# A change to a kernel

A Trainium2 kernel in Tile. Each change is traced through the code before it is run; then its result is given, and at the end why.

## The inputs

The reference program's inputs, by name, type and shape:

~~~text
L0_attn_x: float32 [16, 256, 128]
L0_attn_Wq: float32 [1024, 128]
L0_attn_Wk: float32 [256, 128]
L0_attn_Wv: float32 [256, 128]
L0_attn_Wo: float32 [128, 1024]
L0_attn_qA: float32 [8, 128]
L0_attn_qB: float32 [1024, 8]
L0_attn_kA: float32 [8, 128]
L0_attn_kB: float32 [256, 8]
L0_attn_vA: float32 [8, 128]
L0_attn_vB: float32 [256, 8]
L0_attn_oA: float32 [8, 1024]
L0_attn_oB: float32 [128, 8]
L0_ffn_router_w: float32 [8, 128]
L0_ffn_router_b: float32 [8]
L0_ffn_lang_w: float32 [4, 128]
L0_ffn_lang_b: float32 [4]
L0_ffn_w1: float32 [8, 128, 512]
L0_ffn_b1: float32 [8, 512]
L0_ffn_w2: float32 [8, 512, 128]
L0_ffn_b2: float32 [8, 128]
L1_attn_W_qkv: float32 [128, 384]
L1_attn_b_qkv: float32 [384]
L1_attn_W_out: float32 [128, 128]
L1_attn_b_out: float32 [128]
L1_ffn_gw: float32 [128, 32]
L1_ffn_gb: float32 [32]
L1_ffn_w1: float32 [32, 128, 64]
L1_ffn_b1: float32 [32, 64]
L1_ffn_w3: float32 [32, 128, 64]
L1_ffn_b3: float32 [32, 64]
L1_ffn_w2: float32 [32, 64, 128]
L1_ffn_b2: float32 [32, 128]
L1_ffn_sw1: float32 [128, 128]
L1_ffn_sb1: float32 [128]
L1_ffn_sw3: float32 [128, 128]
L1_ffn_sb3: float32 [128]
L1_ffn_sw2: float32 [128, 128]
L1_ffn_sb2: float32 [128]
~~~

## The kernel

This version passes the check below.

~~~python
import math
from contextlib import ExitStack
import concourse.bass as bass
import concourse.tile as tile
from concourse import mybir
from concourse.ap import dram_disjoint_views
from concourse._compat import with_exitstack
F32 = mybir.dt.float32
F32R = mybir.dt.float32r
BF16 = mybir.dt.bfloat16
I32 = mybir.dt.int32
U32 = mybir.dt.uint32
AF = mybir.ActivationFunctionType
ALU = mybir.AluOpType
AX = mybir.AxisListType
PSUM = bass.MemoryType.PSUM
DRAM = bass.MemoryType.DRAM
SP = mybir.EngineType.SP
P = 128
NB = 16
NT = 32
T = NT * P
D = 128
EPS = 1e-5
HQ, HKV, HD = 16, 4, 64
E0, K0, F0, SL0 = 8, 2, 512, 256
S0 = T * K0 // SL0 + E0
R0 = T + SL0
W0 = 2 * F0 + 4 + D
H1, D1 = 16, 8
E1, K1, F1, SL1 = 32, 4, 64, 128
S1 = T * K1 // SL1 + E1
R1 = T + SL1
W1 = 4 * F1 + 1
def bc(ap, shape):
    return ap.to_broadcast(shape)
class Plan:
    def __init__(self):
        self.acts = []
    def at(self, t, fn, *args):
        self.acts.append((t, len(self.acts), fn, args))
    def steps(self, t, dt, gen, n):
        for k in range(n - 1):
            self.at(t + k * dt, next, gen, None)
        self.at(t + (n - 1) * dt, lambda: list(gen))
    def run(self):
        for _, _, fn, args in sorted(self.acts, key=lambda z: z[:2]):
            fn(*args)
@with_exitstack
def mk_kernel(ctx, tc, a, out, stop=None):
    nc = tc.nc
    V, A, G, PE = nc.vector, nc.scalar, nc.gpsimd, nc.tensor
    const = ctx.enter_context(tc.tile_pool(name="const", bufs=1))
    ps = ctx.enter_context(tc.tile_pool(name="ps", bufs=6, space=PSUM))
    psa = ctx.enter_context(tc.tile_pool(name="psa", bufs=2, space=PSUM))
    class _Small:
        pool = None
        def tile(self, *args, **kw):
            return self.pool.tile(*args, **kw)
    small = _Small()
    def small_pool(c, name):
        small.pool = c.enter_context(tc.tile_pool(name=name, bufs=3))
    def bank(tag, shape):
        if tag == "av":
            t = psa.tile([P, 512], F32, tag="av", name="av")
        else:
            t = ps.tile([P, 512], F32, tag="b", name="b")
        n = 1
        for s in shape:
            n *= s
        v = t[:, :n]
        if len(shape) == 2:
            v = v.rearrange("p (a b) -> p a b", a=shape[0])
        elif len(shape) == 3:
            v = v.rearrange("p (a b c) -> p a b c", a=shape[0], b=shape[1])
        return v
    def load(name, shape, src, eng=None, dt=F32):
        t = const.tile(shape, dt, name=name, tag=name)
        (eng or nc.sync).dma_start(t, src)
        return t
    ident = load("ident", [P, P], a["c_ident"])
    x_sb = const.tile([P, NT, D], F32, name="x_sb")
    xin = a["x"].rearrange("(t p) d -> p t d", p=P)
    for c in range(8):
        nc.sync.dma_start(x_sb[:, 4 * c : 4 * c + 4, :], xin[:, 4 * c : 4 * c + 4, :])
    upper = const.tile([P, P], BF16, name="upper")
    ones = const.tile([P, P], BF16, name="ones")
    V.memset(ones, 1.0)
    half = const.tile([P, 8], F32, name="half")
    V.memset(half, -0.5)
    iota = load("iota", [P, 40], a["c_iota"])
    V.tensor_copy(upper, load("upf", [P, P], a["c_upper"]))
    zero = const.tile([P, SL0 // P * D], F32, name="zero")
    V.memset(zero, 0.0)
    def ln_stats(src):
        st = small.tile([P, 2, 6], F32, name="st")
        mv = small.tile([P, 2, 2], F32, name="mv")
        rs = small.tile([P, 2], F32, name="rs")
        for i in range(2):
            V.bn_stats(st[:, i, :], src[:, i, :])
            V.bn_aggr(mv[:, i, :], st[:, i, :])
        G.tensor_scalar(rs, mv[:, :, 1], EPS, None, ALU.add)
        G.tensor_tensor(rs, rs, half[:, 0:2], ALU.pow)
        return mv, rs
    def ln_apply(src, mv, rs, tag, pool):
        h = pool.tile([P, 2, D], F32, name=tag, tag=tag)
        for i in range(2):
            V.tensor_scalar(h[:, i, :], src[:, i, :], mv[:, i, 0:1], rs[:, i : i + 1],
                            ALU.subtract, ALU.mult)
        return h
    def transpose2(h, tag):
        pt = bank(tag, [2, P])
        for i in range(2):
            PE.transpose(pt[:, i, :], h[:, i, :], ident)
        return pt
    def split_T(h, pool, tag):
        pt = transpose2(h, "m")
        hi = pool.tile([P, 2, P], F32R, name=tag + "h", tag=tag + "h")
        lo = pool.tile([P, 2, P], F32R, name=tag + "l", tag=tag + "l")
        A.copy(hi, pt)
        V.tensor_tensor(lo, pt, hi.bitcast(F32), ALU.subtract)
        return hi, lo
    def split(pool, w, shape, name):
        hi = pool.tile(shape, F32R, name=name + "_h", tag=name + "_h")
        lo = pool.tile(shape, F32R, name=name + "_l", tag=name + "_l")
        A.copy(hi, w)
        V.tensor_tensor(lo, w, hi.bitcast(F32), ALU.subtract)
        return hi, lo
    def route_common(Ek, Kk, ix, carry, tabs, b, h, views, sfx):
        pos_all, posf_all, ixf_all = tabs
        ixf = ixf_all[:, 2 * b : 2 * b + 2, :]
        V.tensor_copy(ixf, ix[:, :, 0:Kk])
        oh = small.tile([P, 2, Kk, Ek], F32, name="oh" + sfx)
        for i in range(2):
            V.tensor_tensor(oh[:, i], bc(iota[:, None, 0:Ek], [P, Kk, Ek]),
                            bc(ixf[:, i, :, None], [P, Kk, Ek]), ALU.is_equal)
        mk = small.tile([P, 2, Ek], BF16, name="mk" + sfx)
        if Kk == 2:
            V.tensor_tensor(mk, oh[:, :, 0, :], oh[:, :, 1, :], ALU.add)
        else:
            with nc.allow_low_precision("0/1 counts are exact in bfloat16"):
                V.tensor_reduce(mk, oh.rearrange("p i k e -> p i e k"), AX.X, ALU.add)
        yield
        rk = bank("m", [3, Ek])
        PE.matmul(rk[:, 0, :], upper, mk[:, 0, :], start=True, stop=True)
        PE.matmul(rk[:, 1, :], upper, mk[:, 1, :], start=True, stop=False)
        PE.matmul(rk[:, 1, :], ones, mk[:, 0, :], start=False, stop=True)
        PE.matmul(rk[:, 2, :], ones, mk[:, 0, :], start=True, stop=False)
        PE.matmul(rk[:, 2, :], ones, mk[:, 1, :], start=False, stop=True)
        yield
        pf = small.tile([P, 2, Ek], F32, name="pf" + sfx)
        V.tensor_tensor(pf, rk[:, 0:2, :], bc(carry[:, None, :], [P, 2, Ek]), ALU.add)
        V.tensor_tensor(carry, rk[:, 2, :], carry, ALU.add)
        pm = small.tile([P, 2, Kk, Ek], F32, name="pm" + sfx)
        for i in range(2):
            V.tensor_tensor(pm[:, i], oh[:, i], bc(pf[:, i, None, :], [P, Kk, Ek]), ALU.mult)
        pr = posf_all[:, 2 * b : 2 * b + 2, :]
        V.tensor_reduce(pr, pm, AX.X, ALU.add)
        V.tensor_copy(pos_all[:, 2 * b : 2 * b + 2, :], pr)
        for i in range(2):
            for k in range(Kk):
                yield
                n = (2 * b + i) * Kk + k
                G.indirect_dma_start(
                    out=views[n],
                    out_offset=bass.IndirectOffsetOnAxis(
                        ap=pos_all[:, 2 * b + i, k : k + 1], axis=0),
                    in_=h[:, i, :], in_offset=None)
    def slot_table(Ek, Rk, SLk, Sk, carry, basev, views, nv0, sfx):
        sh = int(math.log2(SLk))
        ng = (Sk + P - 1) // P
        cur = small.tile([1, Ek], I32, name="cur" + sfx)
        V.tensor_copy(cur, carry[0:1, :])
        _, tails = nc.values_load_multi_w_load_instructions(
            cur[0:1, :], engines=[SP], min_val=0, max_val=Ek * Rk - SLk,
            skip_runtime_bounds_check_because="counts are at most the token count")
        for e, v in enumerate(tails):
            nc.sync.dma_start(
                views[nv0 + e][bass.ds(v, SLk), :].rearrange("(p i) d -> p (i d)", p=P),
                zero[:, : SLk // P * D])
        cnt = small.tile([P, Ek], F32, name="cnt" + sfx)
        V.tensor_tensor(cnt, carry, basev, ALU.subtract)
        V.tensor_scalar(cnt, cnt, float(SLk - 1), None, ALU.add)
        ci = small.tile([P, Ek], I32, name="ci" + sfx)
        V.tensor_copy(ci, cnt)
        V.tensor_scalar(ci, ci, sh, None, ALU.arith_shift_right)
        nt = small.tile([P, Ek], F32, name="nt" + sfx)
        V.tensor_copy(nt, ci)
        cum = small.tile([P, Ek], F32, name="cum" + sfx)
        one = small.tile([P, Ek], F32, name="one" + sfx)
        V.memset(one, 1.0)
        V.tensor_tensor_scan(cum, one, nt, 0.0, ALU.mult, ALU.add)
        dl = small.tile([P, Ek], F32, name="dl" + sfx)
        V.tensor_tensor(dl, cum, nt, ALU.subtract)
        V.scalar_tensor_tensor(dl, dl, float(SLk), basev, ALU.mult, ALU.subtract)
        tab = small.tile([P, ng, 2], F32, name="tab" + sfx)
        cmp = small.tile([P, ng, Ek], F32, name="cmp" + sfx)
        prod = small.tile([P, ng, Ek], F32, name="prod" + sfx)
        ev = small.tile([P, ng], F32, name="ev" + sfx)
        jv = small.tile([P, ng], F32, name="jv" + sfx)
        va = small.tile([P, ng], F32, name="va" + sfx)
        sv = iota[:, 32 : 32 + ng]
        for g in range(ng):
            V.tensor_scalar(cmp[:, g, :], cum, sv[:, g : g + 1], None, ALU.is_le)
        V.tensor_tensor(prod, cmp, bc(nt[:, None, :], [P, ng, Ek]), ALU.mult)
        V.tensor_reduce(ev, cmp, AX.X, ALU.add)
        V.tensor_reduce(jv, prod, AX.X, ALU.add)
        V.tensor_tensor(jv, sv, jv, ALU.subtract)
        V.tensor_scalar(va, ev, float(Ek), float(SLk), ALU.is_lt, ALU.mult)
        V.tensor_tensor(jv, jv, va, ALU.mult)
        V.scalar_tensor_tensor(tab[:, :, 0], ev, float(Rk), jv, ALU.mult, ALU.add)
        V.tensor_scalar(tab[:, :, 1], ev, float(Ek - 1), None, ALU.min)
        tp = bank("m", [ng, 128])
        for g in range(ng):
            PE.transpose(tp[0:2, g, :], tab[:, g, :], ident)
        ti = small.tile([2, ng * P], I32, name="ti" + sfx)
        V.tensor_copy(ti, tp[0:2].rearrange("p a b -> p (a b)"))
        t1 = small.tile([1, ng * P], I32, name="tr" + sfx)
        nc.sync.dma_start(t1, ti[1:2, :])
        return [ti[0:1, :], t1], dl
    def y_positions(Ek, Kk, tabs, dl, sfx):
        pos_all, posf_all, ixf_all = tabs
        CH = 256 // Ek
        for c in range(NT * Kk // CH):
            sl = lambda t: t.rearrange("p t k -> p (t k)")[:, c * CH : (c + 1) * CH]
            oh = small.tile([P, CH, Ek], F32, name="yo" + sfx)
            V.tensor_tensor(oh, bc(iota[:, None, 0:Ek], [P, CH, Ek]),
                            bc(sl(ixf_all)[:, :, None], [P, CH, Ek]), ALU.is_equal)
            V.tensor_tensor(oh, oh, bc(dl[:, None, :], [P, CH, Ek]), ALU.mult)
            ad = small.tile([P, CH], F32, name="ya" + sfx)
            V.tensor_reduce(ad, oh, AX.X, ALU.add)
            V.tensor_tensor(sl(pos_all), sl(posf_all), ad, ALU.add)
    def slot_regs(rows, s, n, lim):
        vals = []
        for r, t in enumerate(rows):
            _, v = nc.values_load_multi_w_load_instructions(
                t[0:1, s : s + n], engines=[SP], min_val=0, max_val=lim[r],
                skip_runtime_bounds_check_because="slot tables are bounded by construction")
            vals.append(v)
        return vals
    xb0 = nc.dram_tensor("xb0", [E0 * R0 + SL0, D], F32, kind="Internal").ap()
    yb0 = nc.dram_tensor("yb0", [S0 * SL0, D], F32, kind="Internal").ap()
    xv0 = dram_disjoint_views(xb0, NT * K0 + E0 + 1)
    base0 = load("base0", [P, E0], a["c_base0"])
    carry0 = load("carry0", [P, E0], a["c_base0"])
    pos0 = const.tile([P, NT, K0], I32, name="pos0")
    posf0 = const.tile([P, NT, K0], F32, name="posf0")
    ixf0 = const.tile([P, NT, K0], F32, name="ixf0")
    tabs0 = (pos0, posf0, ixf0)
    wgt0 = const.tile([P, NT, K0], F32, name="wgt0")
    nc.sync.dma_start(
        xv0[NT * K0 + E0][E0 * R0 : E0 * R0 + SL0, :].rearrange("(p i) d -> p (i d)", p=P), zero)
    with ExitStack() as c0:
        wp = c0.enter_context(tc.tile_pool(name="w0", bufs=1))
        wqh = wp.tile([P, HQ * HD], F32R, name="wqh")
        wql = wp.tile([P, HQ * HD], F32R, name="wql")
        wkvh = wp.tile([P, 512], F32R, name="wkvh")
        wkvl = wp.tile([P, 512], F32R, name="wkvl")
        wo = wp.tile([P, 8, D], F32, name="wo")
        with tc.tile_pool(name="prep", bufs=1) as pp:
            def lt(name, shape, src):
                t = pp.tile(shape, F32, name=name, tag=name)
                nc.sync.dma_start(t, src)
                return t
            wq = lt("wq", [P, 1024], a["wqT"])
            wkv = lt("wkv", [P, 512], a["wkvT"])
            wo_in = lt("wo_in", [P, 8, D], a["woT"])
            qa = lt("qa", [8, P], a["qA"])
            ka = lt("ka", [8, P], a["kA"])
            va_ = lt("va_", [8, P], a["vA"])
            oa = lt("oa", [8, 1024], a["oA"])
            qb = lt("qb", [8, 1024], a["qBT"])
            kb = lt("kb", [8, 256], a["kBT"])
            vb = lt("vb", [8, 256], a["vBT"])
            ob = lt("ob", [8, P], a["oBT"])
            for c in range(2):
                lp = bank("m", [512])
                PE.matmul(lp, qa, qb[:, c * 512 : (c + 1) * 512], start=True, stop=True)
                sl = wq[:, c * 512 : (c + 1) * 512]
                V.scalar_tensor_tensor(sl, lp, 2.0, sl, ALU.mult, ALU.add)
            lp = bank("m", [512])
            PE.matmul(lp[:, 0:256], ka, kb, start=True, stop=True)
            PE.matmul(lp[:, 256:512], va_, vb, start=True, stop=True)
            V.scalar_tensor_tensor(wkv, lp, 2.0, wkv, ALU.mult, ALU.add)
            for c in range(2):
                lp = bank("m", [4, P])
                for j in range(4):
                    jj = 4 * c + j
                    PE.matmul(lp[:, j, :], oa[:, jj * P : (jj + 1) * P], ob, start=True, stop=True)
                V.scalar_tensor_tensor(wo[:, 4 * c : 4 * c + 4, :], lp, 2.0,
                                       wo_in[:, 4 * c : 4 * c + 4, :], ALU.mult, ALU.add)
            A.copy(wqh, wq)
            V.tensor_tensor(wql, wq, wqh.bitcast(F32), ALU.subtract)
            A.copy(wkvh, wkv)
            V.tensor_tensor(wkvl, wkv, wkvh.bitcast(F32), ALU.subtract)
        wk = c0.enter_context(tc.tile_pool(name="wk0", bufs=2))
        w3 = c0.enter_context(tc.tile_pool(name="wk03", bufs=3))
        small_pool(c0, "sm0")
        def ld(name, shape, src):
            t = wp.tile(shape, F32, name=name, tag=name)
            nc.sync.dma_start(t, src)
            return t
        cq = ld("cq", [P, 2, HD], a["c_cq"])
        sq = ld("sq", [P, 2, HD], a["c_sq"])
        ck = ld("ck", [P, 2, HD], a["c_ck"])
        sk = ld("sk", [P, 2, HD], a["c_sk"])
        rw = ld("rw", [P, 12], a["rw"])
        rb = ld("rb", [P, 12], a["rb"])
        rdd = [nc.dram_tensor(f"rdd{i}", [4, 256], F32, kind="Internal").ap() for i in range(4)]
        pl = Plan()
        def rope(src, nh, ct, st, i, key):
            t1 = wk.tile([P, nh, HD], F32, name="t1", tag="t1" + key)
            t2 = wk.tile([P, nh, HD], F32, name="t2", tag="t2" + key)
            V.tensor_tensor(t1, src, bc(ct[:, i, None, :], [P, nh, HD]), ALU.mult)
            V.tensor_tensor(t2[:, :, 0:32], src[:, :, 32:64],
                            bc(st[:, i, None, 0:32], [P, nh, 32]), ALU.mult)
            V.tensor_tensor(t2[:, :, 32:64], src[:, :, 0:32],
                            bc(st[:, i, None, 32:64], [P, nh, 32]), ALU.mult)
            return t1, t2
        def proj(hi, lo, i, wh, wl, c0_, n):
            pq = bank("m", [n])
            cs = slice(c0_, c0_ + n)
            PE.matmul(pq, hi[:, i, :], wh[:, cs], start=True, stop=False)
            PE.matmul(pq, lo[:, i, :], wh[:, cs], start=False, stop=False)
            PE.matmul(pq, hi[:, i, :], wl[:, cs], start=False, stop=True)
            return pq
        def plan_qkv(b):
            t0 = HQ * b
            r = {}
            xb = x_sb[:, 2 * b : 2 * b + 2, :]
            def stats():
                r["mv"], r["rs"] = ln_stats(xb)
            def norm():
                r["h"] = ln_apply(xb, r["mv"], r["rs"], "h", wk)
            def tr():
                r["hi"], r["lo"] = split_T(r["h"], wk, "hT")
                r["V"] = w3.tile([P, 2, 256], F32, name="VT", tag="VT")
            pl.at(t0 - 18.6, stats)
            pl.at(t0 - 17.6, norm)
            pl.at(t0 - 17.1, tr)
            def kv(i):
                pk = proj(r["hi"], r["lo"], i, wkvh, wkvl, 0, 512)
                A.copy(r["V"][:, i, :], pk[:, 256:512])
                r["kt", i] = rope(pk[:, 0:256].rearrange("p (h d) -> p h d", h=HKV),
                                  HKV, ck, sk, i, "k")
            def kadd(i):
                t1, t2 = r["kt", i]
                G.tensor_tensor(t1, t1, t2, ALU.add)
                kh = wk.tile([P, HKV, 2, HD], F32, name="kh", tag="kh")
                r["k", 0, i] = kh
            def khi(i):
                kb_ = bc(r["kt", i][0][:, :, None, :], [P, HKV, 2, HD])
                A.copy(r["k", 0, i].bitcast(F32R), kb_)
            def klo(i):
                kb_ = bc(r["kt", i][0][:, :, None, :], [P, HKV, 2, HD])
                kl = wk.tile([P, HKV, 2, HD], F32, name="kl", tag="kl")
                G.tensor_tensor(kl, kb_, r["k", 0, i], ALU.subtract)
                r["k", 1, i] = kl
            def ktr(w, c):
                if c == 0:
                    nm_ = "KL" if w else "KH"
                    r[nm_] = wk.tile([P, HKV, 256], F32R, name=nm_, tag=nm_)
                dst = r["KL"] if w else r["KH"]
                pt = bank("m", [2, 2, P])
                for hh in range(2):
                    for i in range(2):
                        PE.transpose(pt[:, hh, i, :], r["k", w, i][:, 2 * c + hh, :, :]
                                     .rearrange("p a b -> p (a b)"), ident)
                A.copy(dst[:, 2 * c : 2 * c + 2, :], pt.rearrange("p a b c -> p a (b c)"))
            for i in range(2):
                t = t0 - 15.6 + i
                pl.at(t, kv, i)
                pl.at(t + 0.8, kadd, i)
                pl.at(t + 1.7, khi, i)
                pl.at(t + 2.2, klo, i)
            for n, (w, c) in enumerate(((0, 0), (0, 1), (1, 0), (1, 1))):
                pl.at(t0 - 11.1 + n, ktr, w, c)
            def q(c, i):
                pq = proj(r["hi"], r["lo"], i, wqh, wql, c * 512, 512)
                r["qt", i] = rope(pq.rearrange("p (h d) -> p h d", h=8), 8, cq, sq, i, f"q{i}")
                r["q", i] = wk.tile([P, 8, 2, HD], F32, name="qs", tag=f"qs{i}")
            def qadd(c, i):
                t1, t2 = r["qt", i]
                G.tensor_tensor(r["q", i][:, :, 0, :].bitcast(F32R), t1, t2, ALU.add)
            def qsub(c, i):
                t1, t2 = r["qt", i]
                G.tensor_tensor(t1, t1, r["q", i][:, :, 0, :], ALU.subtract)
            def qlo(c, i):
                t1, t2 = r["qt", i]
                G.tensor_tensor(r["q", i][:, :, 1, :], t1, t2, ALU.add)
            def qtr(c, d):
                if c == 0 and d == 0:
                    r["T1"] = wk.tile([P, HQ, 256], F32R, name="T1", tag="T1")
                pt = bank("m", [2, 2, P])
                for hh in range(2):
                    for i in range(2):
                        PE.transpose(pt[:, hh, i, :], r["q", i][:, 2 * d + hh, :, :]
                                     .rearrange("p a b -> p (a b)"), ident)
                h0 = 8 * c + 2 * d
                A.copy(r["T1"][:, h0 : h0 + 2, :], pt.rearrange("p a b c -> p a (b c)"))
            for c, tq in ((0, -13.6), (1, -7.6)):
                for i in range(2):
                    t = t0 + tq + i
                    pl.at(t, q, c, i)
                    pl.at(t + 0.8, qadd, c, i)
                    pl.at(t + 1.5, qsub, c, i)
                    pl.at(t + 2.2, qlo, c, i)
                for d in range(4):
                    pl.at(t0 + tq + 4.0 + 0.5 * d, qtr, c, d)
            return r
        def plan_heads(b, r):
            t0 = HQ * b
            def sc(h):
                if h == 0:
                    r["ao"] = wk.tile([P, 8, 256], F32, name="ao", tag="ao")
                g = h // 4
                if h % 4 == 0:
                    r["den", g] = small.tile([P, 2, 4], F32, name="den")
                sp = bank("s", [2, 256])
                for i in range(2):
                    lh = r["T1"][:, h, i * P : (i + 1) * P]
                    PE.matmul(sp[:, i, :], lh, r["KH"][:, g, :], start=True, stop=False)
                    PE.matmul(sp[:, i, :], lh, r["KL"][:, g, :], start=False, stop=True)
                r["s", h] = sp
            def mx(h):
                nm = small.tile([P, 2], F32, name="nm")
                V.tensor_reduce(nm, r["s", h], AX.X, ALU.max, negate=True)
                r["nm", h] = nm
            def ex(h):
                pr = w3.tile([P, 2, 256], F32, name="pr", tag="pr")
                den = r["den", h // 4]
                for i in range(2):
                    A.activation(pr[:, i, :], r["s", h][:, i, :], AF.Exp,
                                 bias=r["nm", h][:, i : i + 1],
                                 accum_out=den[:, i, h % 4 : h % 4 + 1])
                r["p", h] = pr
            def trp(h):
                tp = bank("t", [2, 256])
                for kt in range(2):
                    for i in range(2):
                        PE.transpose(tp[:, kt, i * P : (i + 1) * P],
                                     r["p", h][:, i, kt * P : (kt + 1) * P], ident)
                r["tp", h] = tp
            def cp(h):
                pt = w3.tile([P, 2, 256], F32, name="pt", tag="pt", bufs=4)
                if h % 2 == 0:
                    V.tensor_copy(pt, r["tp", h])
                else:
                    A.copy(pt, r["tp", h])
                r["pt", h] = pt
            def avm(h):
                g, j = h // 4, (h % 4) // 2
                if j == 0:
                    r["av", g] = bank("av", [2, 256])
                for kt in range(2):
                    for e in range(2):
                        PE.matmul(r["av", g][64 * e : 64 * e + 64, j, :],
                                  r["V"][:, kt, g * HD : (g + 1) * HD],
                                  r["pt", h - 1 + e][:, kt, :], start=(kt == 0), stop=(kt == 1))
            def rcp(g):
                rd = small.tile([P, 2, 4], F32, name="rd")
                V.reciprocal(rd, r["den", g])
                r["rd", g] = rd
            def rtr(g):
                rt = bank("m", [256])
                for i in range(2):
                    PE.transpose(rt[0:4, i * P : (i + 1) * P], r["rd", g][:, i, :], ident)
                r4 = small.tile([4, 256], F32, name="r4")
                A.copy(r4, rt[0:4, :])
                dv = rdd[(b * HKV + g) % 4]
                nc.sync.dma_start(dv, r4)
                bcn = w3.tile([P, 2, 256], F32, name="bcn", tag="bcn")
                for s in range(2):
                    nc.sync.dma_start(bcn[64 * s : 64 * s + 64, :, :],
                                      bass.AP(dv.tensor, dv.offset + s * 256,
                                              [[0, 64], [512, 2], [1, 256]]))
                r["bcn", g] = bcn
            def nrm(g):
                V.tensor_tensor(r["ao"][:, 2 * g : 2 * g + 2, :], r["av", g], r["bcn", g],
                                ALU.mult)
            for h in range(HQ):
                n = t0 + h
                pl.at(n, sc, h)
                pl.at(n + 0.45, mx, h)
                pl.at(n + 0.9, ex, h)
                pl.at(n + 2.2, trp, h)
                pl.at(n + 2.5, cp, h)
                if h % 2 == 1:
                    pl.at(n + 3.7, avm, h)
            for g in range(HKV):
                n = t0 + 4 * g + 3
                pl.at(n + 1.6, rcp, g)
                pl.at(n + 2.3, rtr, g)
                pl.at(n + 6.0, nrm, g)
            def outp(i):
                if i == 0:
                    r["po"] = bank("m", [2, D])
                for j in range(8):
                    PE.matmul(r["po"][:, i, :], r["ao"][:, j, i * P : (i + 1) * P], wo[:, j, :],
                              start=(j == 0), stop=(j == 7))
            def res():
                xb = x_sb[:, 2 * b : 2 * b + 2, :]
                V.tensor_tensor(xb, r["po"], xb, ALU.add)
            pl.at(t0 + 21.6, outp, 0)
            pl.at(t0 + 22.1, outp, 1)
            pl.at(t0 + 22.6, res)
            pl.steps(t0 + 23.6, 0.8, route0(b), 12)
        def route0(b):
            xb = x_sb[:, 2 * b : 2 * b + 2, :]
            mv, rs = ln_stats(xb)
            yield
            h = ln_apply(xb, mv, rs, "h2", w3)
            yield
            pt = transpose2(h, "m")
            hT = wk.tile([P, 2, P], F32, name="h2T", tag="h2T")
            A.copy(hT, pt)
            yield
            lg = bank("m", [2, 12])
            for i in range(2):
                PE.matmul(lg[:, i, :], hT[:, i, :], rw, start=True, stop=True)
            L = small.tile([P, 2, 12], F32, name="L")
            V.tensor_tensor(L, lg, bc(rb[:, None, :], [P, 2, 12]), ALU.add)
            m4 = small.tile([P, 2], F32, name="m4")
            V.tensor_reduce(m4, L[:, :, 8:12], AX.X, ALU.max, negate=True)
            e4 = small.tile([P, 2, 4], F32, name="e4")
            V.tensor_tensor(e4, L[:, :, 8:12], bc(m4[:, :, None], [P, 2, 4]), ALU.add)
            yield
            A.activation(e4, e4, AF.Exp)
            yield
            s4 = small.tile([P, 2], F32, name="s4")
            V.tensor_reduce(s4, e4, AX.X, ALU.add)
            V.reciprocal(s4, s4)
            lp5 = small.tile([P, 2, 5], F32, name="lp5")
            V.memset(lp5[:, :, 4:5], 0.0)
            V.tensor_tensor(lp5[:, :, 0:4], e4, bc(s4[:, :, None], [P, 2, 4]), ALU.mult)
            ew = small.tile([P, 2, 4], F32, name="ew")
            V.tensor_tensor(ew, lp5[:, :, 0:4], lp5[:, :, 1:5], ALU.add)
            L2 = small.tile([P, 2, 8], F32, name="L2")
            for q in range(2):
                V.scalar_tensor_tensor(L2[:, :, 4 * q : 4 * q + 4], ew, 0.1,
                                       L[:, :, 4 * q : 4 * q + 4], ALU.mult, ALU.add)
            m8 = small.tile([P, 2], F32, name="m8")
            V.tensor_reduce(m8, L2, AX.X, ALU.max, negate=True)
            e8 = small.tile([P, 2, 8], F32, name="e8")
            V.tensor_tensor(e8, L2, bc(m8[:, :, None], [P, 2, 8]), ALU.add)
            yield
            A.activation(e8, e8, AF.Exp)
            yield
            s8 = small.tile([P, 2], F32, name="s8")
            V.tensor_reduce(s8, e8, AX.X, ALU.add)
            V.reciprocal(s8, s8)
            V.tensor_tensor(e8, e8, bc(s8[:, :, None], [P, 2, 8]), ALU.mult)
            v8 = small.tile([P, 2, 8], F32, name="v8")
            ix = small.tile([P, 2, 8], U32, name="ix")
            for i in range(2):
                V.max(v8[:, i, :], e8[:, i, :])
                V.max_index(ix[:, i, :], v8[:, i, :], e8[:, i, :])
            sw = small.tile([P, 2], F32, name="sw")
            V.tensor_tensor(sw, v8[:, :, 0], v8[:, :, 1], ALU.add)
            V.reciprocal(sw, sw)
            V.tensor_tensor(wgt0[:, 2 * b : 2 * b + 2, :], v8[:, :, 0:2],
                            bc(sw[:, :, None], [P, 2, 2]), ALU.mult)
            yield from route_common(E0, K0, ix, carry0, tabs0, b, h, xv0, "0")
        for b in range(NB):
            plan_heads(b, plan_qkv(b))
        with tc.manual_schedule():
            pl.run()
        if stop == "a0":
            nc.sync.dma_start(out.rearrange("(t p) d -> p t d", p=P), x_sb)
            return
    with ExitStack() as c0:
        small_pool(c0, "sm0b")
        rows0, dl0 = slot_table(E0, R0, SL0, S0, carry0, base0, xv0, NT * K0, "0")
        y_positions(E0, K0, tabs0, dl0, "0")
        wr = c0.enter_context(tc.tile_pool(name="wr0", bufs=3))
        wk = c0.enter_context(tc.tile_pool(name="f0", bufs=2))
        GRP = 8
        for s in range(S0):
            if s % GRP == 0:
                xr, er = slot_regs(rows0, s, GRP, (E0 * R0, E0 - 1))
            j = s % GRP
            xg = wr.tile([P, 2, D], F32, name="xg")
            nc.sync.dma_start(xg, xb0[bass.ds(xr[j], SL0), :].rearrange("(p i) d -> p i d", p=P))
            wt = wr.tile([P, W0], F32, name="wt")
            nc.sync.dma_start(wt, a["rec0"][bass.ds(er[j], 1), :, :].rearrange("a p f -> p (a f)"))
            w1h, w1l = split(wk, wt[:, 0:F0], [P, F0], "w1")
            hi, lo = split_T(xg, wk, "xT")
            hT = wk.tile([P, 4, 256], F32, name="hTT")
            for c in range(2):
                pu = bank("s", [2, 256])
                for m in range(2):
                    cs = slice((2 * c + m) * P, (2 * c + m + 1) * P)
                    PE.matmul(pu[:, m, :], w1h[:, cs], hi, start=True, stop=False)
                    PE.matmul(pu[:, m, :], w1h[:, cs], lo, start=False, stop=False)
                    PE.matmul(pu[:, m, :], w1l[:, cs], hi, start=False, stop=True)
                for m in range(2):
                    q = 2 * c + m
                    A.activation(hT[:, q, :], pu[:, m, :], AF.Gelu,
                                 bias=wt[:, 2 * F0 + q : 2 * F0 + q + 1])
            py = bank("t", [2, D])
            for i in range(2):
                for q in range(4):
                    PE.matmul(py[:, i, :], hT[:, q, i * P : (i + 1) * P],
                              wt[:, F0 + q * D : F0 + (q + 1) * D],
                              start=(q == 0), stop=(q == 3))
            yg = wr.tile([P, 2, D], F32, name="yg")
            V.tensor_tensor(yg, py, bc(wt[:, None, 2 * F0 + 4 : W0], [P, 2, D]), ALU.add)
            nc.sync.dma_start(
                yb0[s * SL0 : (s + 1) * SL0, :].rearrange("(p i) d -> p i d", p=P), yg)
    xb1 = nc.dram_tensor("xb1", [E1 * R1 + SL1, D], F32, kind="Internal").ap()
    yb1 = nc.dram_tensor("yb1", [S1 * SL1, D], F32, kind="Internal").ap()
    xv1 = dram_disjoint_views(xb1, NT * K1 + E1 + 1)
    base1 = load("base1", [P, E1], a["c_base1"])
    carry1 = load("carry1", [P, E1], a["c_base1"])
    pos1 = const.tile([P, NT, K1], I32, name="pos1")
    posf1 = const.tile([P, NT, K1], F32, name="posf1")
    ixf1 = const.tile([P, NT, K1], F32, name="ixf1")
    tabs1 = (pos1, posf1, ixf1)
    wgt1 = const.tile([P, NT, K1], F32, name="wgt1")
    const1 = ctx.enter_context(tc.tile_pool(name="const1", bufs=1))
    h4T = const1.tile([P, NB, 2, P], F32, name="h4T")
    nc.sync.dma_start(xv1[NT * K1 + E1][E1 * R1 : E1 * R1 + SL1, :], zero[:, 0:D])
    with ExitStack() as c1:
        wp = c1.enter_context(tc.tile_pool(name="w1", bufs=1))
        wk = c1.enter_context(tc.tile_pool(name="wk1", bufs=2))
        w3 = c1.enter_context(tc.tile_pool(name="wk13", bufs=3))
        small_pool(c1, "sm1")
        def ld(name, shape, src):
            t = wp.tile(shape, F32, name=name, tag=name)
            nc.sync.dma_start(t, src)
            return t
        wqkv = ld("wqkv", [P, 384], a["wqkv"])
        wqkh, wqkl = split(wp, wqkv, [P, 384], "wqkv")
        bq = ld("bq", [1, 384], a["bqkv"])
        bqh, bql = split(wp, bq, [1, 384], "bq")
        on1 = wp.tile([1, P], F32R, name="on1")
        V.memset(on1.bitcast(F32), 1.0)
        wout = ld("wout", [P, D], a["wout"])
        bout = ld("bout", [P, D], a["bout"])
        gw = ld("gw", [P, E1], a["gw"])
        gb = ld("gb", [P, E1], a["gb"])
        NBUF = 2
        QS, KS, VS = [], [], []
        for n in range(NBUF):
            for lst, nm_ in ((QS, "QS"), (KS, "KS"), (VS, "VS")):
                t = wp.tile([P, 2, H1, 32], F32, name=f"{nm_}{n}")
                V.memset(t, 0.0)
                lst.append(t)
            V.memset(KS[n][:, :, :, 0:1], 1.0)
            V.memset(KS[n][:, :, :, 25:26], 1.0)
            V.memset(VS[n][:, :, :, 8:9], 1.0)
        def stackT(src, tag):
            dst = wk.tile([P, 4, 256], F32R, name=tag, tag=tag)
            for c in range(2):
                pt = bank("m", [2, 2, P])
                for gg in range(2):
                    g = 2 * c + gg
                    for i in range(2):
                        PE.transpose(pt[:, gg, i, :], src[:, i, 4 * g : 4 * g + 4, :]
                                     .rearrange("p a b -> p (a b)"), ident)
                A.copy(dst[:, 2 * c : 2 * c + 2, :], pt.rearrange("p a b c -> p a (b c)"))
            return dst
        def l1_attn(b):
            qs, ks, vs = QS[b % NBUF], KS[b % NBUF], VS[b % NBUF]
            xb = x_sb[:, 2 * b : 2 * b + 2, :]
            for i in range(2):
                for k in range(K0):
                    yk = w3.tile([P, D], F32, name="yk", tag=f"yk{k}")
                    G.indirect_dma_start(
                        out=yk, out_offset=None, in_=yb0,
                        in_offset=bass.IndirectOffsetOnAxis(
                            ap=pos0[:, 2 * b + i, k : k + 1], axis=0))
                    V.scalar_tensor_tensor(xb[:, i, :], yk, wgt0[:, 2 * b + i, k : k + 1],
                                           xb[:, i, :], ALU.mult, ALU.add)
            mv, rs = ln_stats(xb)
            h = ln_apply(xb, mv, rs, "h3", wk)
            hi, lo = split_T(h, wk, "hT1")
            for i in range(2):
                pq = bank("m", [384])
                PE.matmul(pq, hi[:, i, :], wqkh, start=True, stop=False)
                PE.matmul(pq, lo[:, i, :], wqkh, start=False, stop=False)
                PE.matmul(pq, hi[:, i, :], wqkl, start=False, stop=False)
                PE.matmul(pq, on1, bqh, start=False, stop=False)
                PE.matmul(pq, on1, bql, start=False, stop=True)
                p3 = pq.rearrange("p (c h d) -> p c h d", c=3, h=H1)
                q, k, v = p3[:, 0], p3[:, 1], p3[:, 2]
                for o in (1, 17):
                    A.copy(qs[:, i, :, o : o + 8].bitcast(F32R), q)
                V.tensor_tensor(qs[:, i, :, 9:17], q, qs[:, i, :, 1:9], ALU.subtract)
                for o in (1, 9):
                    A.copy(ks[:, i, :, o : o + 8].bitcast(F32R), k)
                V.tensor_tensor(ks[:, i, :, 17:25], k, ks[:, i, :, 1:9], ALU.subtract)
                A.copy(vs[:, i, :, 0:8], v)
            kT = stackT(ks, "kT")
            qT = stackT(qs, "qT")
            nm = small.tile([P, 2, H1], F32, name="nm1")
            for h_ in range(H1):
                g, r = h_ // 4, 32 * (h_ % 4)
                sp = bank("s", [2, 256])
                for i in range(2):
                    PE.matmul(sp[:, i, :], qT[r : r + 32, g, i * P : (i + 1) * P],
                              kT[r : r + 32, g, :], start=True, stop=True,
                              tile_position=(r, 0))
                V.tensor_reduce(nm[:, :, h_], sp, AX.X, ALU.max, negate=True)
            V.tensor_copy(qs[:, :, :, 0].bitcast(F32R), nm)
            V.tensor_tensor(qs[:, :, :, 25], nm, qs[:, :, :, 0], ALU.subtract)
            qT2 = stackT(qs, "qT2")
            V.memset(qs[:, :, :, 0:1], 0.0)
            V.memset(qs[:, :, :, 25:26], 0.0)
            avs = wk.tile([P, 4, 256], F32, name="avs")
            for g in range(4):
                if g % 2 == 0:
                    av = bank("av", [2, 256])
                pts = []
                for j in range(4):
                    r = 32 * j
                    sp = bank("t", [2, 256])
                    for kt in range(2):
                        PE.matmul(sp[:, kt, :], kT[r : r + 32, g, kt * P : (kt + 1) * P],
                                  qT2[r : r + 32, g, :], start=True, stop=True,
                                  tile_position=(r, 0))
                    pt = w3.tile([P, 2, 256], F32, name="pt1", tag=f"pt{j}")
                    A.activation(pt, sp, AF.Exp)
                    pts.append(pt)
                for kt in range(2):
                    for j in range(4):
                        PE.matmul(av[32 * j : 32 * j + 32, g % 2, :], vs[:, kt, 4 * g + j, :],
                                  pts[j][:, kt, :], start=(kt == 0), stop=(kt == 1))
                if g % 2 == 1:
                    A.copy(avs[:, g - 1 : g + 1, :], av)
            o = wk.tile([P, 2, H1, D1], F32, name="o1")
            for i in range(2):
                pt = bank("m", [H1, 32])
                for g in range(4):
                    PE.transpose(pt[:, 4 * g : 4 * g + 4, :].rearrange("p a b -> p (a b)"),
                                 avs[:, g, i * P : (i + 1) * P], ident)
                rd = small.tile([P, H1], F32, name="rd1")
                V.reciprocal(rd, pt[:, :, 8])
                V.tensor_scalar(rd, rd, 1.0 / math.sqrt(D), None, ALU.mult)
                V.tensor_tensor(o[:, i], pt[:, :, 0:8], bc(rd[:, :, None], [P, H1, D1]), ALU.mult)
            pt = bank("m", [2, P])
            for i in range(2):
                PE.transpose(pt[:, i, :], o[:, i].rearrange("p a b -> p (a b)"), ident)
            oT = wk.tile([P, 2, P], F32, name="oT")
            A.copy(oT, pt)
            xo = wk.tile([P, 2, D], F32, name="xo")
            G.tensor_tensor(xo, xb, bc(bout[:, None, :], [P, 2, D]), ALU.add)
            po = bank("m", [2, D])
            for i in range(2):
                PE.matmul(po[:, i, :], oT[:, i, :], wout, start=True, stop=True)
            V.tensor_tensor(xb, po, xo, ALU.add)
        def route1(b):
            xb = x_sb[:, 2 * b : 2 * b + 2, :]
            mv, rs = ln_stats(xb)
            h = ln_apply(xb, mv, rs, "h4", w3)
            pt = transpose2(h, "m")
            hT = h4T[:, b]
            A.copy(hT, pt)
            lg = bank("m", [2, E1])
            for i in range(2):
                PE.matmul(lg[:, i, :], hT[:, i, :], gw, start=True, stop=True)
            L = small.tile([P, 2, E1], F32, name="L1")
            V.tensor_tensor(L, lg, bc(gb[:, None, :], [P, 2, E1]), ALU.add)
            m = small.tile([P, 2], F32, name="mm1")
            V.tensor_reduce(m, L, AX.X, ALU.max, negate=True)
            e = small.tile([P, 2, E1], F32, name="e1")
            V.tensor_tensor(e, L, bc(m[:, :, None], [P, 2, E1]), ALU.add)
            A.activation(e, e, AF.Exp)
            s = small.tile([P, 2], F32, name="s1")
            V.tensor_reduce(s, e, AX.X, ALU.add)
            V.reciprocal(s, s)
            sc = small.tile([P, 2, E1], F32, name="sc1")
            V.tensor_tensor(sc, e, bc(s[:, :, None], [P, 2, E1]), ALU.mult)
            s4 = sc.rearrange("p i (g c) -> p (i g) c", c=4)
            pa = small.tile([P, 16, 6], F32, name="pa1")
            V.tensor_tensor(pa[:, :, 0:2], s4[:, :, 0:2], s4[:, :, 2:4], ALU.add)
            V.tensor_tensor(pa[:, :, 2:5], s4[:, :, 0:3], s4[:, :, 1:4], ALU.add)
            V.tensor_tensor(pa[:, :, 5:6], s4[:, :, 0:1], s4[:, :, 3:4], ALU.add)
            gs = small.tile([P, 2, 8], F32, name="gs1")
            V.tensor_reduce(gs.rearrange("p i g -> p (i g)"), pa, AX.X, ALU.max)
            gv = small.tile([P, 2, 8], F32, name="gv1")
            gi = small.tile([P, 2, 8], U32, name="gi1")
            for i in range(2):
                V.max(gv[:, i, :], gs[:, i, :])
                V.max_index(gi[:, i, :], gv[:, i, :], gs[:, i, :])
            gf = small.tile([P, 2, 4], F32, name="gf1")
            V.tensor_copy(gf, gi[:, :, 0:4])
            gk = small.tile([P, 2, 8, 4], F32, name="gk1")
            for i in range(2):
                V.tensor_tensor(gk[:, i], bc(iota[:, 0:8, None], [P, 8, 4]),
                                bc(gf[:, i, None, :], [P, 8, 4]), ALU.is_equal)
            kp = small.tile([P, 2, 8], F32, name="kp1")
            V.tensor_reduce(kp, gk, AX.X, ALU.add)
            V.tensor_scalar(kp, kp, 2.0, -1.0, ALU.mult, ALU.add)
            ms = small.tile([P, 2, E1], F32, name="ms1")
            V.tensor_tensor(ms.rearrange("p i (g c) -> p (i g) c", c=4), s4,
                            bc(kp.rearrange("p i g -> p (i g)")[:, :, None], [P, 16, 4]), ALU.min)
            v8 = small.tile([P, 2, 8], F32, name="v81")
            ix = small.tile([P, 2, 8], U32, name="ix1")
            for i in range(2):
                V.max(v8[:, i, :], ms[:, i, :])
                V.max_index(ix[:, i, :], v8[:, i, :], ms[:, i, :])
            V.tensor_copy(wgt1[:, 2 * b : 2 * b + 2, :], v8[:, :, 0:4])
            list(route_common(E1, K1, ix, carry1, tabs1, b, h, xv1, "1"))
        for b in range(NB):
            l1_attn(b)
            route1(b)
        if stop == "a1":
            nc.sync.dma_start(out.rearrange("(t p) d -> p t d", p=P), x_sb)
            return
    with ExitStack() as c1:
        small_pool(c1, "sm1b")
        rows1, dl1 = slot_table(E1, R1, SL1, S1, carry1, base1, xv1, NT * K1, "1")
        y_positions(E1, K1, tabs1, dl1, "1")
        wp = c1.enter_context(tc.tile_pool(name="ws", bufs=1))
        wr = c1.enter_context(tc.tile_pool(name="wr1", bufs=4))
        wk = c1.enter_context(tc.tile_pool(name="f1", bufs=3))
        def ld(name, shape, src):
            t = wp.tile(shape, F32, name=name, tag=name)
            nc.sync.dma_start(t, src)
            return t
        sw1 = ld("sw1", [P, P], a["sw1"])
        sw3 = ld("sw3", [P, P], a["sw3"])
        sw2 = ld("sw2", [P, P], a["sw2"])
        sb1 = ld("sb1", [P, 1], a["sb1"])
        sb3 = ld("sb3", [P, 1], a["sb3"])
        sb2 = ld("sb2", [P, D], a["sb2"])
        NH = 4
        HH = []
        for n in range(NH):
            t = wp.tile([65, P], F32, name=f"HH{n}")
            V.memset(t, 1.0)
            HH.append(t)
        def shared(b):
            hT = h4T[:, b].rearrange("p a b -> p (a b)")
            pa = bank("s", [2, 256])
            PE.matmul(pa[:, 0, :], sw1, hT, start=True, stop=True)
            PE.matmul(pa[:, 1, :], sw3, hT, start=True, stop=True)
            s = wk.tile([P, 256], F32, name="ss")
            A.activation(s, pa[:, 0, :], AF.Silu, bias=sb1)
            gt = wk.tile([P, 256], F32, name="sg")
            V.scalar_tensor_tensor(gt, pa[:, 1, :], sb3, s, ALU.add, ALU.mult)
            xb = x_sb[:, 2 * b : 2 * b + 2, :]
            G.tensor_tensor(xb, xb, bc(sb2[:, None, :], [P, 2, D]), ALU.add)
            po = bank("t", [2, D])
            for i in range(2):
                PE.matmul(po[:, i, :], gt[:, i * P : (i + 1) * P], sw2, start=True, stop=True)
            V.tensor_tensor(xb, po, xb, ALU.add)
        for b in range(NB):
            shared(b)
        GRP = 8
        for s in range(S1):
            if s % GRP == 0:
                xr, er = slot_regs(rows1, s, GRP, (E1 * R1, E1 - 1))
            j = s % GRP
            xg = wr.tile([P, D], F32, name="xg1")
            nc.sync.dma_start(xg, xb1[bass.ds(xr[j], SL1), :])
            wt = wr.tile([P, W1], F32, name="wt1")
            nc.sync.dma_start(wt, a["rec1"][bass.ds(er[j], 1), :, :].rearrange("a p f -> p (a f)"))
            px = bank("m", [P])
            PE.transpose(px, xg, ident)
            xT = wk.tile([P, P], F32, name="xT1")
            A.copy(xT, px)
            pu = bank("s", [P])
            PE.matmul(pu, wt[:, 0:P], xT, start=True, stop=True)
            sl = wk.tile([P, P], F32, name="sl")
            A.activation(sl[64:128, :], pu[0:64, :], AF.Silu, bias=wt[0:64, 256:257])
            hh = HH[s % NH]
            V.scalar_tensor_tensor(hh[0:64, :], pu[64:128, :], wt[64:128, 256:257], sl[64:128, :],
                                   ALU.add, ALU.mult)
            py = bank("t", [D])
            PE.matmul(py, hh, wt[0:65, P : 2 * P], start=True, stop=True)
            yg = wr.tile([P, D], F32, name="yg1")
            V.tensor_copy(yg, py)
            nc.sync.dma_start(yb1[s * SL1 : (s + 1) * SL1, :], yg)
        ov = out.rearrange("(t p) d -> p t d", p=P)
        for t in range(NT):
            for k in range(K1):
                yk = wr.tile([P, D], F32, name="yk1", tag=f"yk1{k}")
                G.indirect_dma_start(
                    out=yk, out_offset=None, in_=yb1,
                    in_offset=bass.IndirectOffsetOnAxis(ap=pos1[:, t, k : k + 1], axis=0))
                V.scalar_tensor_tensor(x_sb[:, t, :], yk, wgt1[:, t, k : k + 1], x_sb[:, t, :],
                                       ALU.mult, ALU.add)
            if t % 4 == 3:
                nc.sync.dma_start(ov[:, t - 3 : t + 1, :], x_sb[:, t - 3 : t + 1, :])
def _layout(inp):
    import numpy as np
    f = lambda n: np.asarray(inp[n])
    c = np.ascontiguousarray
    d = {}
    perm = np.concatenate([np.arange(0, HD, 2), np.arange(1, HD, 2)])
    pq = (np.arange(HQ)[:, None] * HD + perm[None, :]).reshape(-1)
    pk = (np.arange(HKV)[:, None] * HD + perm[None, :]).reshape(-1)
    d["x"] = f("L0_attn_x").reshape(T, D)
    d["wqT"] = f("L0_attn_Wq")[pq].T
    d["wkvT"] = np.concatenate([f("L0_attn_Wk")[pk], f("L0_attn_Wv")], 0).T
    d["woT"] = f("L0_attn_Wo").T.reshape(8, P, D).transpose(1, 0, 2)
    for n in "qkvo":
        d[n + "A"] = f(f"L0_attn_{n}A")
    d["qBT"] = f("L0_attn_qB")[pq].T
    d["kBT"] = f("L0_attn_kB")[pk].T
    d["vBT"] = f("L0_attn_vB").T
    d["oBT"] = f("L0_attn_oB").T
    d["rw"] = np.concatenate([f("L0_ffn_router_w"), f("L0_ffn_lang_w")], 0).T
    rep = lambda v: np.broadcast_to(v, (P,) + v.shape)
    d["rb"] = rep(np.concatenate([f("L0_ffn_router_b"), f("L0_ffn_lang_b")]))
    d["rec0"] = np.concatenate(
        [f("L0_ffn_w1"),
         f("L0_ffn_w2").reshape(E0, 4, P, D).transpose(0, 2, 1, 3).reshape(E0, P, 4 * D),
         f("L0_ffn_b1").reshape(E0, 4, P).transpose(0, 2, 1),
         np.broadcast_to(f("L0_ffn_b2")[:, None, :], (E0, P, D))], 2)
    d["wqkv"] = f("L1_attn_W_qkv")
    d["bqkv"] = f("L1_attn_b_qkv")[None, :]
    d["wout"] = f("L1_attn_W_out")
    d["bout"] = rep(f("L1_attn_b_out"))
    d["gw"] = f("L1_ffn_gw")
    d["gb"] = rep(f("L1_ffn_gb"))
    w2 = f("L1_ffn_w2")
    w2p = np.zeros((E1, P, D), w2.dtype)
    w2p[:, :F1] = w2
    w2p[:, F1] = f("L1_ffn_b2")
    d["rec1"] = np.concatenate(
        [f("L1_ffn_w1"), f("L1_ffn_w3"), w2p,
         np.concatenate([f("L1_ffn_b1"), f("L1_ffn_b3")], 1)[:, :, None]], 2)
    d["sw1"], d["sw3"], d["sw2"] = f("L1_ffn_sw1"), f("L1_ffn_sw3"), f("L1_ffn_sw2")
    d["sb1"], d["sb3"] = f("L1_ffn_sb1")[:, None], f("L1_ffn_sb3")[:, None]
    d["sb2"] = rep(f("L1_ffn_sb2"))
    f32 = np.float32
    inv = f32(1.0) / np.power(f32(10000.0), np.arange(0, HD, 2, dtype=f32) / f32(HD)).astype(f32)
    fr = (np.arange(256, dtype=f32)[:, None] * inv[None, :]).astype(f32)
    cos, sin = np.cos(fr).astype(f32), np.sin(fr).astype(f32)
    ct = np.concatenate([cos, cos], 1).reshape(2, P, HD).transpose(1, 0, 2)
    st = np.concatenate([-sin, sin], 1).reshape(2, P, HD).transpose(1, 0, 2)
    d["c_ck"], d["c_sk"] = ct, st
    d["c_cq"], d["c_sq"] = ct * f32(0.125), st * f32(0.125)
    d["c_ident"] = np.eye(P, dtype=f32)
    d["c_upper"] = np.triu(np.ones((P, P), f32), 1)
    io = np.zeros((P, 40), f32)
    io[:, :32] = np.arange(32)
    for g in range(8):
        io[:, 32 + g] = np.arange(P) + g * P
    d["c_iota"] = io
    d["c_base0"] = rep((np.arange(E0) * R0).astype(f32))
    d["c_base1"] = rep((np.arange(E1) * R1).astype(f32))
    return {k: c(v) for k, v in d.items()}
def kernel(**inputs):
    import concourse.bacc as _bacc
    import concourse.tile as _tile
    from concourse.bass_utils import run_bass_kernel_spmd as _run
    d = _layout(inputs)
    nc = _bacc.Bacc("TRN2", target_bir_lowering=False, num_devices=1)
    arrays, aps = {}, {}
    for n, v in d.items():
        arrays[f"in_{n}_dram"] = v
        aps[n] = nc.dram_tensor(f"in_{n}_dram", v.shape, mybir.dt.from_np(v.dtype),
                                kind="ExternalInput").ap()
    out = nc.dram_tensor("out_0_dram", (T, D), F32, kind="ExternalOutput").ap()
    with _tile.TileContext(nc) as tc:
        mk_kernel(tc, aps, out)
    r = _run(nc, [arrays], core_ids=[0])
    return r.results[0]["out_0_dram"].reshape(NB, 256, D)
~~~

## The check

Each version is built for the chip and then run in the instruction-level simulator with its race detector on. The run must end, and the outputs must be finite and agree with the reference within bounds. A version can fail by a data race, a semaphore race, a deadlock, NaN or inf, wrong values, a read of memory that it has not written, or a refusal by the build. The simulator fills memory that was never written with NaN and refuses most reads of bytes that still belong to an earlier tile. Tile gives a tile its slot at its first write; tiles of one tag take their slots in the order in which the code first writes them, while other ready work may be reordered; a deadlock over slots is found when the kernel is built.

## Change 1, to the kernel above

~~~diff
--- before.py
+++ after.py
@@ -335,9 +335,9 @@
             def tr():
                 r["hi"], r["lo"] = split_T(r["h"], wk, "hT")
                 r["V"] = w3.tile([P, 2, 256], F32, name="VT", tag="VT")
-            pl.at(t0 - 18.6, stats)
-            pl.at(t0 - 17.6, norm)
-            pl.at(t0 - 17.1, tr)
+            pl.at(t0 - 19.6, stats)
+            pl.at(t0 - 18.2, norm)
+            pl.at(t0 - 17.6, tr)
             def kv(i):
                 pk = proj(r["hi"], r["lo"], i, wkvh, wkvl, 0, 512)
                 A.copy(r["V"][:, i, :], pk[:, 256:512])
@@ -368,7 +368,7 @@
                                      .rearrange("p a b -> p (a b)"), ident)
                 A.copy(dst[:, 2 * c : 2 * c + 2, :], pt.rearrange("p a b c -> p a (b c)"))
             for i in range(2):
-                t = t0 - 15.6 + i
+                t = t0 - 16.4 + i * 0.7
                 pl.at(t, kv, i)
                 pl.at(t + 0.8, kadd, i)
                 pl.at(t + 1.7, khi, i)
@@ -398,7 +398,7 @@
                                      .rearrange("p a b -> p (a b)"), ident)
                 h0 = 8 * c + 2 * d
                 A.copy(r["T1"][:, h0 : h0 + 2, :], pt.rearrange("p a b c -> p a (b c)"))
-            for c, tq in ((0, -13.6), (1, -7.6)):
+            for c, tq in ((0, -14.6), (1, -8.6)):
                 for i in range(2):
                     t = t0 + tq + i
                     pl.at(t, q, c, i)
@@ -406,7 +406,7 @@
                     pl.at(t + 1.5, qsub, c, i)
                     pl.at(t + 2.2, qlo, c, i)
                 for d in range(4):
-                    pl.at(t0 + tq + 4.0 + 0.5 * d, qtr, c, d)
+                    pl.at(t0 + tq + 5.5 + 0.7 * d, qtr, c, d)
             return r
         def plan_heads(b, r):
             t0 = HQ * b
~~~

### Trace

1. Hunks in order.
   - Hunk 1: `stats`, `norm`, `tr` move to t0-19.6, -18.2, -17.6 (tags `st`, `mv`, `rs`, `h`, `hTh`, `hTl`; one PSUM bank of tag `b`).
   - Hunk 2: the `kv` base becomes t0-16.4 with spacing 0.7 (tags `VT`, `t1k`, `t2k`, `kh`, `kl`).
   - Hunk 3: the `q` bases become -14.6 and -8.6 (tags `t1q0/1`, `t2q0/1`, `qs0/1`).
   - Hunk 4: `qtr` moves to tq+5.5+0.7d (tag `T1`, PSUM banks).

2. Hunk 1. `Plan.run` sorts actions by time, and closures run in that order under `tc.manual_schedule()`. For b=0, `stats` at -19.6 fills `r["mv"]`, `r["rs"]`; `norm` at -18.2 reads them; `tr` at -17.6 reads `r["h"]`. Producers precede consumers. `hTh` is last read by `q(1,1)` at t0-7.6, and the next block writes at t0-1.6 in a two-slot tag. The x slice of a block is rewritten only by its own `res` at t0+22.6. This hunk is ordered.

3. Hunk 2. `kv(0)`, `kv(1)` run at -16.4, -15.7, after `tr`. `kadd` follows at -15.6, -14.9, `khi` at -14.7, -14.0, `klo` at -14.2, -13.5. The first `ktr` for KH stays at -11.1 and for KL at -9.1, after every write. `VT` is first written at t0-16.4 and last read by `avm(15)` at t0+18.7; with three slots, its successor writes at t0+31.6. Nothing overlaps.

4. Hunks 3 and 4 times for b=0.
   - `q(0,0)` -14.6, `q(0,1)` -13.6; their `qlo` at -12.4 and -11.4.
   - `q(1,0)` -8.6, `q(1,1)` -7.6; `qadd` -7.8, -6.8; `qsub` -7.1, -6.1; `qlo` -6.4, -5.4.
   - `qtr(0,d)`: -14.6+5.5+0.7d = -9.1, -8.4, -7.7, -7.0.
   - `qtr(1,d)`: -3.1, -2.4, -1.7, -1.0, all before `sc(0)` at 0.

5. Does `qtr(0,d)` still find the c=0 tile? The key carries no c: `r["q", i] = wk.tile([P, 8, 2, HD], F32, name="qs", tag=f"qs{i}")` in `q`, and `qtr` looks up `r["q", i][:, 2 * d + hh, :, :]` when it executes. `q(1,0)` at -8.6 rebinds `r["q", 0]`. `qtr(0,0)` at -9.1 is safe. `qtr(0,1)` at -8.4 comes 0.2 later and gets the new c=1 tile for i=0.

6. Who has written that new tile by -8.4? `q` only creates it; `rope` writes `t1` and `t2`, not `qs`. The first writer of half 0 is `qadd(1,0)` at -7.8, and of half 1 `qlo(1,0)` at -6.4. So the transpose at -8.4 reads both halves of rows 2 and 3 of a tile with no write traced before it, and with no slot yet, since a slot comes with the first write. A dependency on a later write cannot be formed from this order.

7. The remaining trips. `qtr(0,2)` at -7.7 finds half 0 written at -7.8, but half 1 not. `qtr(0,3)` at -7.0 finds i=0 still missing half 1, and i=1 rebound at -7.6 with no write until -6.8. The old spacing gave `qtr(0,3)` at -13.6+4.0+1.5 = -8.1 against `q(1,0)` at -7.6, so the old order kept the lookup on c=0. A middle block shifts every time by 16b, so the same inversion occurs for all 16 blocks.

8. Could slots or banks fail earlier? `T1` starts at t0-9.1, its last read is `sc(15)` at t0+15, and the second-next block writes at t0+22.9. For the six `b` banks, take the score tile between `sc` at phase 7.0 and `ex` at 7.9: a `trp` bank at 7.2, `q` at 7.4 and `qtr` at 7.6 come in between, fewer than six. No PSUM cycle shows in that busy stretch.

9. Weighing. The one fault is certain and is met in block 0 at -8.4: the transpose consumes `qs0` bytes that no instruction has written. NaN or wrong scores would be its consequence, and a slot stall at build time is a lesser possibility, because the read has no slot to bind to. The forecast is a read of unwritten memory.

Verdict before the run: it reads memory that it has not written, or goes out of bounds (chance of passing: 3 in 100).

### Result

The version produced NaN or inf.

~~~text
NonfiniteError: b_292 has 32768 nan elements, 50%
~~~

## Trying a fix

Steps 5 and 6 found it: `qtr(0,1)` at -8.4 looks up the tile `q(1,0)` bound at -8.6. Its unwritten i=0 half gives 2·128·128 = 32768 NaN elements, 50% of a 128×512 bank, likely `b_292`. A repair must keep both c tiles addressable.

~~~diff
--- before.py
+++ after.py
@@ -379,14 +379,14 @@
                 pq = proj(r["hi"], r["lo"], i, wqh, wql, c * 512, 512)
                 r["qt", i] = rope(pq.rearrange("p (h d) -> p h d", h=8), 8, cq, sq, i, f"q{i}")
-                r["q", i] = wk.tile([P, 8, 2, HD], F32, name="qs", tag=f"qs{i}")
+                r["q", c, i] = wk.tile([P, 8, 2, HD], F32, name="qs", tag=f"qs{i}")
             def qadd(c, i):
                 t1, t2 = r["qt", i]
-                G.tensor_tensor(r["q", i][:, :, 0, :].bitcast(F32R), t1, t2, ALU.add)
+                G.tensor_tensor(r["q", c, i][:, :, 0, :].bitcast(F32R), t1, t2, ALU.add)
             def qsub(c, i):
                 t1, t2 = r["qt", i]
-                G.tensor_tensor(t1, t1, r["q", i][:, :, 0, :], ALU.subtract)
+                G.tensor_tensor(t1, t1, r["q", c, i][:, :, 0, :], ALU.subtract)
             def qlo(c, i):
                 t1, t2 = r["qt", i]
-                G.tensor_tensor(r["q", i][:, :, 1, :], t1, t2, ALU.add)
+                G.tensor_tensor(r["q", c, i][:, :, 1, :], t1, t2, ALU.add)
             def qtr(c, d):
                 if c == 0 and d == 0:
@@ -395,5 +395,5 @@
                 for hh in range(2):
                     for i in range(2):
-                        PE.transpose(pt[:, hh, i, :], r["q", i][:, 2 * d + hh, :, :]
+                        PE.transpose(pt[:, hh, i, :], r["q", c, i][:, 2 * d + hh, :, :]
                                      .rearrange("p a b -> p (a b)"), ident)
                 h0 = 8 * c + 2 * d
~~~

With c in the key, each `qtr(c, d)` reads the tile that `qadd` and `qlo` of the same c filled, at the new times. Each `qs` tag has two slots, so both c tiles can live together; the next block's c=0 tile is first written at t0+2.2, after the last read at t0-7.0. The `qt` keys keep no c, but their c=0 use ends at -11.4, before -8.6. A PSUM bank cycle is the remaining, small risk. Chance of passing: 93 in 100.

The patched version passed the check.

The pass confirms the shared key as the fault, and the patch cures it: each transpose reads its own chunk's tile, and all of change 1's times stay. The second live `qs` tile was already provided by `wk`'s two slots. No chip run was made. "A repair must keep both c tiles addressable" is too strong: placing `qtr(0,1)`, `qtr(0,2)` and `qtr(0,3)` before -8.6 would also keep their lookups on chunk 0.

## Why change 1 failed

The deciding rule comes from the code: a closure looks its key up when it executes, so the time order chooses the tile. By the check's rule, memory never written holds NaN. Before the change only time protected the shared key: `qtr(0,3)` at -8.1 preceded `q(1,0)` at -7.6. No write is ordered before the read at -8.4, so a chip would transpose whatever bytes lie there into `T1` as Q.

The trace in hindsight. The cause was right, and steps 5 and 6 decided it. The outcome forecast, a read of unwritten memory, was not the failure reported: NaN was, which step 9 named only as a consequence.

Step 2 is false in "is rewritten only by its own `res`": `l1_attn`, `shared` and the last loop also write `x_sb`, all later in the code, so no hazard follows.

Step 9's "a slot stall at build time" did not occur: the failing version built and ran. Its "the read has no slot to bind to" was a guess, and the run shows the build accepting that read. The patched version showed no second fault.

To carry over. When a change retimes closures that share a dictionary key across chunks, compare each lookup's time with the next rebinding of that key. A lookup after the rebinding finds the other chunk's tile, and one that also precedes that tile's first write reads bytes that were never written for it.
